# A change to a kernel

A Trainium2 kernel in raw Bass. Each change is traced through the code before it is run; then its result is given, and at the end why.

## The inputs

From the reference program:

~~~python
kernel_name = 'mk_adaln_d2_jaxref_r8_f4f94f'
~~~

The reference program's inputs, by name, type and shape:

~~~text
L0_attn_hidden_states: float32 [8, 512, 128]
L0_attn_Wq: float32 [128, 1024]
L0_attn_Wk: float32 [128, 256]
L0_attn_Wv: float32 [128, 256]
L0_attn_Wo: float32 [1024, 128]
L0_ffn_gate_w: float32 [8, 128]
L0_ffn_w1: float32 [8, 128, 512]
L0_ffn_w2: float32 [8, 512, 128]
L0_c: float32 [8, 128]
L0_wmod: float32 [128, 768]
L1_attn_w_q: float32 [128, 128]
L1_attn_w_k: float32 [128, 128]
L1_attn_w_v: float32 [128, 128]
L1_attn_w_o: float32 [128, 128]
L1_attn_rel_emb: float32 [65, 8]
L1_ffn_W1: float32 [8, 128, 512]
L1_ffn_b1: float32 [8, 512]
L1_ffn_W2: float32 [8, 512, 128]
L1_ffn_b2: float32 [8, 128]
L1_ffn_Wr: float32 [128, 8]
L1_ffn_br: float32 [8]
L1_c: float32 [8, 128]
L1_wmod: float32 [128, 768]
~~~

## The kernel

This version passes the check below. Parts that the changes do not touch are left out, as marked.

~~~python
from contextlib import ExitStack
import concourse.bass as bass
import numpy as np
from concourse import mybir
F32 = mybir.dt.float32
BF16 = mybir.dt.bfloat16
ALU = mybir.AluOpType
ACT = mybir.ActivationFunctionType
AX = mybir.AxisListType
P = 128
B, S, D = 8, 512, 128
NT = S // P
BANK = 512
H0, KV0, HD0 = 16, 4, 64
PAIRS = H0 // 2
H1, HD1 = 16, 8
RMAX = 32
NREL = RMAX + 1
CH = 16
NCH = P // CH
GRP = 4
E, F = 8, 512
FC = F // P
CAP = 2 * S // E
HALF = 4
EPS = 1e-5
# ... lines 27 to 30 left out
ARENA = 27360
# ... lines 32 to 46 left out
class Program:
# ... lines 48 to 52 left out
    def op(self, engine, wait, emit, *args, **kw):
# ... lines 54 to 57 left out
        self.queue[engine].append((waits, lambda e: emit(e, *args, **kw), token))
        self.last[engine] = token
        return token
    def pe(self, wait, emit, *args, **kw):
        return self.op("tensor", wait, emit, *args, **kw)
    def dve(self, wait, emit, *args, **kw):
        return self.op("vector", wait, emit, *args, **kw)
    def act(self, wait, emit, *args, **kw):
        return self.op("scalar", wait, emit, *args, **kw)
    def pool(self, wait, emit, *args, **kw):
        return self.op("gpsimd", [wait, self.last.get("gpsimd")], emit, *args, **kw)
    def dma_group(self, name):
        return DmaGroup(self.ctx.enter_context(self.nc.semaphore(name)))
    def dma(self, group, out, src, wait=(), engine="sync"):
        waits = [w for w in flat(wait) if w is not None]
        for w in waits:
            w.used = True
        group.count += 1
        self.queue[engine].append((waits, lambda e: e.dma_start(out, src).then_inc(group.sem, 16), None))
    def wait_only(self, engine, wait):
# ... lines 78 to 80 left out
        self.queue[engine].append((waits, None, None))
# ... lines 82 to 157 left out
SWAP = [p ^ 1 for p in range(32)]
# ... lines 159 to 163 left out
        "rope0": np.stack([np.tile(c0, (P // HD0, 1)), np.tile(s0, (P // HD0, 1))], 1),
# ... lines 165 to 188 left out
def build(nc, t, out):
    ctx = ExitStack()
    with ctx:
        prog = Program(nc, ctx)
        pe, dve, act, pool = prog.pe, prog.dve, prog.act, prog.pool
        def sb(name, shape, dt=F32):
            return ctx.enter_context(nc.sbuf_tensor(name, shape, dt))
        psum = ctx.enter_context(nc.psum_tensor("psum", [P, 8, BANK], F32))
        xT = sb("xT", [P, B * S])
        ffw = sb("ffw", [P, 2 * E * F])
        w1 = ffw[:, 0:E * F].rearrange("p (e f) -> p e f", e=E)
        w2 = ffw[:, E * F:2 * E * F].rearrange("p (e c d) -> p e c d", e=E, c=FC)
        arena = sb("arena", [P, ARENA])
        ident = sb("ident", [P, P])
        ident_bf = sb("ident_bf", [P, P], BF16)
        neg_ident = sb("neg_ident", [P, P], BF16)
        ones_bf = sb("ones_bf", [P, P], BF16)
        causal_f = sb("causal_f", [P, P])
        causal = sb("causal", [P, P], BF16)
        modc = sb("modc", [P, 2, B])
        mod_e = sb("mod_e", [P, 2, B])
        mod = sb("mod", [P, 2, 6, B])
        modg = sb("modg", [P, 2, 2, 2, B])
        prob = sb("prob", [P, 2, 4 * BANK])
        colmax = sb("colmax", [P, 2, BANK])
        rowmax = sb("rowmax", [P, 2, GRP])
        negmax = sb("negmax", [P, 2, GRP, P], BF16)
        hT = sb("hT", [P, 2, S])
        rope_a = sb("rope_a", [P, 2, S])
# ... lines 218 to 223 stand in the diff
        stats = sb("stats", [P, NT, 6])
        moments = sb("moments", [P, NT, 2])
        rstd = sb("rstd", [P, NT])
        minus_half = sb("minus_half", [P, NT])
        class Arena:
            at = 0
        def carve(shape, restart=False):
            if restart:
                Arena.at = 0
            n = int(np.prod(shape))
            a = arena[:, Arena.at:Arena.at + n]
            Arena.at += n
            assert Arena.at <= ARENA, Arena.at
            names = "abcd"[:len(shape)]
            if len(shape) == 1:
                return a
            return a.rearrange(f"p ({' '.join(names)}) -> p {' '.join(names)}",
                               **{k: v for k, v in zip(names, shape)})
        bank_free = [[] for _ in range(8)]
        def mm(wait, o, lhsT, rhs, start, stop=True):
            return pe(wait, matmul, o, lhsT, rhs, start=start, stop=stop,
                                               skip_group_check=True)
        def barrier():
# ... lines 247 to 302 stand in the diff
        t_silu = dve([t_e], tensor_tensor, modc[:, :, :], modc[:, :, :], mod_e[:, :, :], ALU.mult)
        for L in range(2):
            for j in range(6):
                t_mod = mm([t_silu, g_const], psum[:, 7, (L * 6 + j) * B:(L * 6 + j + 1) * B],
                           wmod[:, L, j * D:(j + 1) * D], modc[:, L, :], start=(L + j == 0))
        t_mod = dve([t_mod], tensor_copy,
            mod[:, :, :, :].rearrange("p a b c -> p (a b c)"), psum[:, 7, 0:12 * B])
        bank_free[7] = [t_mod]
        SH_A, SC_A, GA_A, SH_B, SC_B, GA_B = range(6)
        t_sc = [dve([t_mod], tensor_scalar, mod[:, :, j, :], mod[:, :, j, :], 1.0, None, ALU.add)
                for j in (SC_A, SC_B)]
        for n, j in enumerate((GA_A, GA_B)):
            g, sgn, mag = mod[:, :, j, :], modg[:, :, n, 0, :], modg[:, :, n, 1, :]
            t1 = dve([t_mod], tensor_scalar, sgn, g, 0.0, 2.0, ALU.is_ge, ALU.mult)
            t2 = dve([t1], tensor_scalar, sgn, sgn, -1.0, None, ALU.add)
            t3 = dve([t_mod], tensor_scalar, mag, g, -1.0, None, ALU.mult)
            t3 = dve([t3], tensor_tensor, mag, mag, g, ALU.max)
            t3 = dve([t3], tensor_scalar, mag, mag, 0.25, None, ALU.max)
# ... lines 321 to 335 stand in the diff
        AUX, CTX = 6, 7
        hT_free = [[], []]
        def tokens_from_xT(b, dst, wait):
            for n in range(NT):
                tk = pe([x_ready[b], bank_free[AUX]], transpose, psum[:, AUX, n * P:(n + 1) * P],
                        xT[:, b * S + n * P:b * S + (n + 1) * P], ident[:, :])
            tk = act([tk, wait], copy, dst, psum[:, AUX, :].rearrange("p (n d) -> p n d", n=NT))
            bank_free[AUX] = [tk]
            return tk
        def normalise(tok, wait):
            for n in range(NT):
                ts = dve([wait], bn_stats, stats[:, n, :], tok[:, n, :])
            for n in range(NT):
                ta = dve([ts], bn_aggr, moments[:, n, :], stats[:, n, :])
            tr = pool([ta], tensor_scalar, moments[:, :, 1], moments[:, :, 1], EPS, None, ALU.add)
            tr = pool([tr, t_mh], tensor_tensor, rstd[:, :], moments[:, :, 1], minus_half[:, :], ALU.pow)
            for n in range(NT):
                tx = dve([tr], tensor_scalar, tok[:, n, :], tok[:, n, :], moments[:, n, 0:1], rstd[:, n:n + 1],
                         ALU.subtract, ALU.mult)
            return tx
        def modulate(b, L, sc, sh, tok, wait, z):
            for n in range(NT):
                tk = pe([wait, bank_free[AUX]], transpose, psum[:, AUX, n * P:(n + 1) * P], tok[:, n, :], ident[:, :])
# ... lines 359 to 362 left out
        NU = H0 // GRP * NT
        def attention(scale, order, emit_scores, emit_values, side):
# ... lines 365 to 421 left out
            for f in side.get(len(st), []):
                f()
        def spread_steps(side, steps, first, last):
            for k, f in enumerate(steps):
                side.setdefault(first + k * (last - first + 1) // len(steps), []).append(f)
# ... lines 427 to 436 stand in the diff
            rotations.append((z, swap_and_add))
        def finish_rotations():
            while rotations:
                rotations.pop(0)[1]()
        def next_rotation():
            rot[0] += 1
            z = rot[0] % 2
            if any(y == z for y, _ in rotations):
                finish_rotations()
            return z
        def project0(b, w, finish):
            z = next_rotation()
# ... lines 449 to 455 stand in the diff
            z2 = b % 2
            tok = xn[:, b * NT:(b + 1) * NT, :]
            def stat():
                st0[b]["xn"] = normalise(tok, x_ready[b])
            def norm():
# ... lines 461 to 467 stand in the diff
                    return st0[b]["k"][kv]
                project0(b, wk[:, kv * P:(kv + 1) * P], fin)
            def value(half):
# ... lines 471 to 477 stand in the diff
            def query(p):
                def fin(w, z):
                    st0[b]["q"][p] = pool([w, q_free[z2]], tensor_tensor, qT[z2][:, p, :], rope_a[:, z, :],
# ... lines 481 to 488 stand in the diff
            rows = HALF * E
            pw, work, sel, eq, cum = (scratch[0:rows, k * S:(k + 1) * S] for k in range(5))
            top8, cnt = scratch[0:rows, 5 * S:5 * S + 8], scratch[0:rows, 5 * S + 8:5 * S + 9]
            v = {}
            def load():
# ... lines 494 to 505 left out
            def threshold():
                thr = top8[:, 7:8]
                t1 = dve([v["top"]], tensor_scalar, sel, pw, thr, None, ALU.is_gt)
                t2 = dve([v["top"]], tensor_scalar, eq, pw, thr, None, ALU.is_equal)
                t3 = dve([t1], tensor_reduce, cnt, sel, AX.X, ALU.add)
# ... lines 511 to 531 left out
        router_done, chosen = {}, {}
# ... lines 533 to 546 left out
        ctx_ready, wo_done = {}, {}
        def values0(u):
# ... lines 549 to 552 left out
            half, zp = g % 2, u["n"] % 2
            rows = slice(64 * half, 64 * half + 64)
# ... lines 555 to 557 left out
            def late():
                tr = dve([tc], reciprocal, ctx_sum[:, 1, zp, :], ctx_sum[:, 1, zp, :])
# ... lines 560 to 564 left out
            if half:
                u["late"] = late
            if u["n"] % NU == NU - 1:
                kv_free[z2] = [tk]
            return tk
        def finish0(b):
# ... lines 571 to 577 stand in the diff
                tx = dve([tk, mod_ready], scalar_tensor_tensor, xT[:, cols], psum[:, AUX, 0:P],
                         mod[:, 0, GA_A, b:b + 1], xT[:, cols], ALU.mult, ALU.add)
                bank_free[AUX] = [tx]
                x_ready[b] = x_ready[b] + [tx]
            def stat():
                tk = tokens_from_xT(b, tok, [])
                st0[b]["xn2"] = normalise(tok, tk)
            def norm():
# ... lines 586 to 611 stand in the diff
                side[b * NU + 8].append(prepare0(b + 2)[0])
        order0 = [(g + m, i, k0) for g in range(0, KV0, 2) for two in (((3, 0), (1, 4)), ((2, 0), (0, 4)))
                  for m in range(2) for i, k0 in two]
# ... lines 615 to 631 stand in the diff
        fold = carve([8, P])
        rope1 = carve([2, S])
        wq1, wk1, wv1, wo1 = (carve([D]) for _ in range(4))
        band = carve([BAND_W])
        band_T = carve([NCH + 2, P])
# ... lines 637 to 641 left out
        g_iota = prog.dma_group("d_iota")
        prog.dma(g_iota, iota, t["iota"])
        prog.dma(g_iota, iota_col, t["iota_col"])
        prog.dma(g_ff0, w1, t["L0_w1"].rearrange("e d f -> d e f"))
        prog.dma(g_ff0, w2, t["L0_w2"].rearrange("e (c p) d -> p e c d", p=P))
        for dst, src in ((wq1, "w_qT"), (wk1, "w_kT"), (wv1, "w_vT"), (wo1, "w_oT"), (fold, "fold"),
# ... lines 648 to 694 stand in the diff
            gate_ready[half] = tg
        rounds = [(x, hb) for hb in range(2) for x in range(E)]
        hid_free, hid_ready = [[], []], {}
        def up0(r):
            x, hb = rounds[r]
            for c in range(FC):
# ... lines 701 to 705 left out
        def down0(r):
            x, hb = rounds[r]
            z, ky = r % 2, 4 + r % 2
            for s in range(4):
                for c in range(FC):
                    tk = mm([hid_ready[r, c], bank_free[ky]], psum[:, ky, s * P:(s + 1) * P],
                            hid[:, z, c, s * CAP:(s + 1) * CAP], w2[:, x, c, :],
                            start=(s == 0 and c == 0), stop=(c == FC - 1))
            hid_free[z] = [tk]
            ty = dve([tk, gate_ready[hb]], tensor_tensor,
                     xin[:, x, 4 * hb:4 * hb + 4, :], psum[:, ky, :].rearrange("p (s d) -> p s d", s=4),
# ... lines 717 to 724 stand in the diff
        for r in range(E):
# ... lines 726 to 740 stand in the diff
        def band_keys(c):
            if c >= NCH:
                return slice(P - RMAX, P)
            first, last = max(CH * c - RMAX, 0), CH * (c + 1)
            return slice(first // 64 * 64, -(-last // 32) * 32)
        def band_slice(c):
            e0 = BAND_E0 - CH * c if c < NCH else BAND_E0 - P - CH * (c - NCH)
            return band[:, e0:e0 + P]
        for c in range(NCH + 2):
            k = c // 4
            tk = pe([t_band], transpose, psum[:, k, (c % 4) * P:(c % 4 + 1) * P], band_slice(c), ident[:, :])
        for k, n in ((0, 4), (1, 4), (2, NCH + 2 - 8)):
# ... lines 753 to 805 stand in the diff
        parts_dram = nc.dram_tensor("qk_parts", (B, 2, P, 3, S), BF16, kind="Internal").ap()
        stack_need = {}
        part_free = [[], []]
        rest_free, xn1_free, ctx1_free, v_free, gm_free = [[]], [[]], [[]], [[]], [[]]
        stack_free, qx_free = [[], []], [[], []]
        qx_ready = {}
        def prepare1(b):
            zb = b % 2
            def load():
                st1[b]["tok"] = tokens_from_xT(b, xn1, xn1_free[0])
            def stat():
                st1[b]["xn"] = normalise(xn1, st1[b]["tok"])
            def norm():
                tk, st1[b]["h"] = modulate(b, 1, SC_A, SH_A, xn1, st1[b]["xn"], zb)
                xn1_free[0] = [tk]
            def make(which):
                w, order, stack = ((wk1, PARTS_K, k_st), (wq1, PARTS_Q, q_st))[which]
                z = next_rotation()
                tk = mm([st1[b]["h"], g_w1, bank_free[AUX]], psum[:, AUX, :], w, hT[:, zb, :], True)
                tr = act([tk, raw_free[z]], copy, raw[:, z, :], psum[:, AUX, :])
                bank_free[AUX] = [tr]
                def fin(wait, z):
                    if which == 0:
                        ta = dve([wait, t_r0, rest_free[0]], scalar_tensor_tensor, rest, rope_a[:, z, :],
                                 rel0_col[:, 0:1], raw[:, z, :], ALU.add, ALU.add)
                    else:
                        ta = pool([wait, rest_free[0]], tensor_tensor, rest, rope_a[:, z, :], raw[:, z, :], ALU.add)
                    t1 = act([ta, part_free[which]], copy, part[:, which, 0, :], rest)
                    t2 = pool([t1], tensor_tensor, rest, rest, part[:, which, 0, :], ALU.subtract)
                    t3 = act([t2], copy, part[:, which, 1, :], rest)
                    t4 = pool([t3], tensor_tensor, part[:, which, 2, :], rest, part[:, which, 1, :], ALU.subtract)
                    rest_free[0] = [t4]
                    g_out = g_parts[which]
                    prog.dma(g_out, parts_dram[b, which], part[:, which, :, :], wait=[t4])
                    written = g_out.so_far()
                    part_free[which] = [written]
                    for r, pp in enumerate(order):
                        row = 64 * zb + HD1 * r
                        prog.dma(g_st[zb][which], stack[row:row + HD1, :, :],
                                 parts_dram[b, which, :, pp, :].rearrange("(h d) s -> d h s", h=H1),
                                 wait=[written, stack_free[zb]])
                    stack_need[b, which] = g_st[zb][which].so_far()
# ... lines 848 to 853 stand in the diff
                tk = mm([st1[b]["h"], g_w1, bank_free[AUX]], psum[:, AUX, n * P:(n + 1) * P],
                        hT[:, zb, n * P:(n + 1) * P], wv1, start=(n == 0))
            hT_free[zb] = [tk]
            for n in range(NT):
                tv = dve([tk, t_v1, v_free[0]], tensor_tensor, head_cols(n, 0),
                         psum[:, AUX, n * P:(n + 1) * P].rearrange("p (a h d) -> p a h d", a=2, h=8),
                         rel0_row.unsqueeze(1).unsqueeze(1).to_broadcast([P, 2, 8, HD1]), ALU.add)
            bank_free[AUX] = [tv]
            st1[b]["v"] = tv
        def expand(b, h):
            z, r0 = (h // GRP) % 2, 64 * (b % 2)
# ... lines 865 to 871 stand in the diff
        order1 = [(g, i, k0) for g in range(H1 // GRP) for i, k0 in ((3, 0), (1, 4), (2, 0), (0, 4))]
        def scores1(u):
            b, g, i, k0 = u["b"], u["g"], u["i"], u["k0"]
            z, r0 = g % 2, 64 * (b % 2)
            for j in range(i + 1):
# ... lines 877 to 880 left out
            mm([consts_ready], psum[:, k0 + i, :], ident_bf[:, :],
               causal[:, :].unsqueeze(1).to_broadcast([P, GRP, P]), False)
            ahead = u["n"] + NT
            if ahead < B * NU:
                expand(ahead // NU, ahead % NU)
            for c in list(range(NCH)) + ([NCH, NCH + 1] if i else []):
# ... lines 887 to 893 stand in the diff
                    stack_free[b % 2] = [tk]
            return tk
        def values1(u):
            b, g, i, z = u["b"], u["g"], u["i"], u["n"] % 2
            pz = prob[:, z, :]
# ... lines 899 to 908 left out
            first = g % 2 == 0 and i == order1[0][1]
# ... lines 910 to 917 left out
            if g % 2 == 1 and i == order1[-1][1]:
                rows = slice(64 * (g // 2), 64 * (g // 2) + 64)
# ... lines 920 to 922 left out
                def late():
                    tr = dve([tc], reciprocal, ctx_sum[:, 1, 0, :], ctx_sum[:, 1, 0, :])
# ... lines 925 to 932 left out
        def finish1(b):
            tk = mm([st1[b]["ctx"], g_w1, bank_free[AUX]], psum[:, AUX, :], wo1, ctx1T, True)
            ctx1_free[0] = [tk]
            cols = slice(b * S, (b + 1) * S)
            tx = dve([tk], scalar_tensor_tensor, xT[:, cols], psum[:, AUX, :], mod[:, 1, GA_A, b:b + 1], xT[:, cols],
# ... lines 938 to 944 stand in the diff
                side.setdefault(b * NU, []).append(lambda b=b: value1(b))
                side.setdefault(b * NU + 3, []).append(lambda b=b: finish1(b - 1))
            if b + 1 < B:
                spread_steps(side, prepare1(b + 1), b * NU, b * NU + 5)
        attention(HD1 ** -0.5, order1, scores1, values1, side)
        barrier()
        hid = carve([2, FC, S], restart=True)
# ... lines 952 to 959 left out
        top = carve([NT, 8])
# ... lines 961 to 963 left out
        xn1 = carve([NT, D])
# ... lines 965 to 970 left out
        hid_free, hid_ready, acc_free, rwT_free, out_free = [[], []], {}, [[], []], [[], []], [None, None]
# ... lines 972 to 1028 left out
        def after2(b):
# ... lines 1030 to 1039 left out
            def store():
# ... lines 1041 to 1047 left out
                prog.dma(g_o, out_v[:, b * NT:(b + 1) * NT, :], out_tok[:, zb, :, :], wait=[to])
# ... lines 1049 to 1074 left out
        side = {}
# ... lines 1076 to 1092 left out
        prog.wait_only("sync", stores)
# ... lines 1094 to 1119 left out
~~~

## The check

Each version is built for the chip and then run in the instruction-level simulator with its race detector on. The run must end, and the outputs must be finite and agree with the reference within bounds. A version can fail by a data race, a semaphore race, a deadlock, NaN or inf, wrong values, a read of memory that it has not written, or a refusal by the build. The simulator fills memory that was never written with NaN and refuses most reads of bytes that still belong to an earlier tile. The race detector takes semaphore waits and drains, with what follows from them, as order. Queue order serves between TensorE's matmuls and transposes, except in the row-tile case below; on another engine it does not order a compute instruction's write after an earlier compute instruction's read, whatever the distance. It also counts as data races, when nothing orders them, two engines on one PSUM bank and 32-partition quadrant, reads included; two matmuls from different row tiles of one tiling mode into one bank and quadrant; and two Pool instructions in which different Q7 cores both read or both write the same 16 partitions, the cores being counted from each operand's start partition. A wait on an engine's compute instruction covers its earlier compute instructions. Most reads of SBUF or PSUM bytes last written under another tensor's name are refused, padding included.

## Change 1, to the kernel above

~~~diff
--- before.py
+++ after.py
@@ -218,6 +218,9 @@
         rope_b = sb("rope_b", [P, 2, S])
         raw = sb("raw", [P, 2, S])
         ctx_sum = sb("ctx_sum", [P, 2, 2, BANK])
+        gmax = sb("gmax", [P, NT])
+        gsum = sb("gsum", [P, NT])
+        gexp = sb("gexp", [P, NT, E])
         prob_tok = sb("prob_tok", [P, NT, B, E])
         pos_bf = sb("pos_bf", [HALF * E, 2, S], BF16)
         posT = sb("posT", [P, NT, B * E])
@@ -247,56 +250,52 @@
             ends = [prog.last[e] for e in ENGINES if e in prog.last]
             for e in ENGINES:
                 prog.wait_only(e, ends)
-        g_const, g_x, g_w0, g_ff0 = (prog.dma_group(n) for n in ("d_const", "d_x", "d_w0", "d_ff0"))
+        g_const, g_x0, g_x, g_w0, g_wo, g_ff0 = (
+            prog.dma_group(n) for n in ("d_const", "d_x0", "d_x", "d_w0", "d_wo", "d_ff0"))
         g_w1, g_ff1 = (prog.dma_group(n) for n in ("d_w1", "d_ff1"))
         xn = carve([B * NT, D], restart=True)
+        wo = carve([PAIRS, D])
+        gate = carve([E])
+        ctxT = carve([PAIRS, S])
+        attention_at = Arena.at
         wq = carve([D * H0 * HD0 // P])
         wk = carve([KV0 * P])
         wv = carve([KV0 * HD0])
-        wo = carve([PAIRS, D])
-        gate = carve([E])
         rope0 = carve([2, S])
-        gmax = carve([NT])
-        gsum = carve([NT])
-        gexp = carve([NT, E])
         kq = ffw[:, :]
         qT = [carve([PAIRS, S]), kq[:, 0:PAIRS * S].rearrange("p (a s) -> p a s", a=PAIRS)]
         kq = kq[:, PAIRS * S:].rearrange("p (c a s) -> p c a s", c=2, a=KV0)
         k_even = [carve([KV0, S]), kq[:, 0, :, :]]
         k_odd = [carve([KV0, S]), kq[:, 1, :, :]]
         v_ones = [carve([NT, KV0, P]) for _ in range(2)]
-        ctxT = carve([PAIRS, S])
         select_at = Arena.at
         assert select_at + 5 * S + 9 <= ARENA
         wmod = ctxT.rearrange("p a s -> p (a s)")[:, 0:12 * D].rearrange("p (a s) -> p a s", a=2)
+        x_tok = t["x"].rearrange("b (n p) d -> p (b n) d", p=P)
+        prog.dma(g_x0, xn[:, 0:NT, :], x_tok[:, 0:NT, :])
         prog.dma(g_const, ident[:, :], t["ident"])
-        prog.dma(g_const, causal_f[:, :], t["causal"])
         prog.dma(g_const, modc[:, 0, :], t["L0_cT"])
         prog.dma(g_const, modc[:, 1, :], t["L1_cT"])
         prog.dma(g_const, wmod[:, 0, :], t["L0_wmod"])
         prog.dma(g_const, wmod[:, 1, :], t["L1_wmod"])
-        prog.dma(g_const, rope0, t["rope0"])
-        x_tok = t["x"].rearrange("b (n p) d -> p (b n) d", p=P)
-        for h in range(2):
-            n = B * NT // 2
-            prog.dma(g_x, xn[:, h * n:(h + 1) * n, :], x_tok[:, h * n:(h + 1) * n, :])
-        prog.dma(g_w0, wq, t["Wq"])
         for c in range(2):
             prog.dma(g_w0, wk.rearrange("p (k c d) -> p k c d", k=KV0, c=2)[:, :, c, :],
                      t["Wk"].rearrange("p (k d) -> p k d", k=KV0))
+        prog.dma(g_w0, rope0, t["rope0"])
+        prog.dma(g_w0, wq, t["Wq"])
         prog.dma(g_w0, wv, t["Wv"])
+        prog.dma(g_x, causal_f[:, :], t["causal"])
+        prog.dma(g_x, xn[:, NT:B * NT, :], x_tok[:, NT:B * NT, :])
         wo_src = t["Wo"].rearrange("(m half a c p) d -> m half p c a d", m=KV0 // 2, half=2, a=2, c=2)
         for m in range(KV0 // 2):
             for half in range(2):
                 for c in range(2):
-                    prog.dma(g_w0, wo[half * HD0:(half + 1) * HD0, 4 * m + 2 * c:4 * m + 2 * c + 2, :],
+                    prog.dma(g_wo, wo[half * HD0:(half + 1) * HD0, 4 * m + 2 * c:4 * m + 2 * c + 2, :],
                              wo_src[m, half, :, c])
-        prog.dma(g_w0, gate, t["gateT"])
+        prog.dma(g_wo, gate, t["gateT"])
         t_ones = dve([], memset, ones_bf[:, :], 1.0)
         t_ident = dve([g_const], tensor_copy, ident_bf[:, :], ident[:, :])
         t_nid = dve([], tensor_scalar, neg_ident[:, :], ident[:, :], -1.0, None, ALU.mult)
-        t_causal = dve([], tensor_copy, causal[:, :], causal_f[:, :])
-        consts_ready = [t_ones, t_ident, t_nid, t_causal]
         t_e = act([g_const], activation, mod_e[:, :, :], modc[:, :, :], ACT.Exp, scale=-1.0)
         t_e = dve([t_e], tensor_scalar, mod_e[:, :, :], mod_e[:, :, :], 1.0, None, ALU.add)
         t_e = dve([t_e], reciprocal, mod_e[:, :, :], mod_e[:, :, :])
@@ -321,15 +320,20 @@
             t_g = dve([t2, t3], tensor_tensor, g, sgn, mag, ALU.mult)
             t_sc.append(t_g)
         mod_ready = t_sc
+        t_causal = dve([g_x], tensor_copy, causal[:, :], causal_f[:, :])
+        consts_ready = [t_ones, t_ident, t_nid, t_causal]
         t_mh = pool([], memset, minus_half[:, :], -0.5)
-        t_kz = [pool([], memset, a, v) for z in range(2) for a, v in (
-            (k_even[z][64:128, :, :], 0.0), (k_odd[z][0:64, :, :], 0.0), (v_ones[z][:, :, :, HD0:P], 1.0))]
+        t_kz = {}
+        def constant_parts(z):
+            t_kz[z] = [pool([], memset, a, v) for a, v in (
+                (k_even[z][64:128, :, :], 0.0), (k_odd[z][0:64, :, :], 0.0), (v_ones[z][:, :, :, HD0:P], 1.0))]
+        constant_parts(0)
         x_ready = [[] for _ in range(B)]
-        for b in range(B):
+        def transpose_x(b):
             k = b % 4
             for n in range(NT):
-                tk = pe([g_x, g_const, bank_free[k]], transpose,
-                    psum[:, k, n * P:(n + 1) * P], xn[:, b * NT + n, :], ident[:, :])
+                tk = pe([g_x if b else g_x0, g_const, bank_free[k]], transpose,
+                        psum[:, k, n * P:(n + 1) * P], xn[:, b * NT + n, :], ident[:, :])
             tk = act([tk], copy, xT[:, b * S:(b + 1) * S], psum[:, k, :])
             bank_free[k] = [tk]
             x_ready[b] = [tk]
@@ -427,10 +431,10 @@
         st0 = [dict(k={}, q={}, v={}) for _ in range(B)]
         raw_free, rope_free = [[], []], [[], []]
         rot, rotations = [0], []
-        def rotate_into(wait_raw, z, table, wait_table, finish):
-            ma = pool([wait_raw, wait_table, rope_free[z]], tensor_tensor, rope_a[:, z, :], raw[:, z, :],
+        def rotate_into(wait_raw, z, table, wait_table, finish, mult=pool):
+            ma = mult([wait_raw, wait_table, rope_free[z]], tensor_tensor, rope_a[:, z, :], raw[:, z, :],
                       table[:, 0, :], ALU.mult)
-            mb = pool([], tensor_tensor, rope_b[:, z, :], raw[:, z, :], table[:, 1, :], ALU.mult)
+            mb = pool([wait_raw, wait_table, rope_free[z]], tensor_tensor, rope_b[:, z, :], raw[:, z, :], table[:, 1, :], ALU.mult)
             def swap_and_add():
                 sw = dve([mb], stream_shuffle, raw[:, z, :], rope_b[:, z, :], SWAP)
                 rope_free[z] = raw_free[z] = [finish([ma, sw], z)]
@@ -449,7 +453,7 @@
             tk = mm([st0[b]["h"], g_w0, bank_free[AUX]], psum[:, AUX, :], w, hT[:, 0, :], True)
             tr = act([tk, raw_free[z]], copy, raw[:, z, :], psum[:, AUX, :])
             bank_free[AUX] = [tr]
-            rotate_into(tr, z, rope0, g_const, finish)
+            rotate_into(tr, z, rope0, g_w0, finish, pool if b else dve)
             return tk
         kv_free, q_free = [[], []], [[], []]
         def prepare0(b):
@@ -461,7 +465,7 @@
                 _, st0[b]["h"] = modulate(b, 0, SC_A, SH_A, tok, st0[b]["xn"], 0)
             def key(kv):
                 def fin(w, z):
-                    pool([w, kv_free[z2], t_kz], tensor_tensor, k_even[z2][0:64, kv, :], rope_a[0:64, z, :],
+                    pool([w, kv_free[z2], t_kz[z2]], tensor_tensor, k_even[z2][0:64, kv, :], rope_a[0:64, z, :],
                          raw[0:64, z, :], ALU.add)
                     st0[b]["k"][kv] = pool([], tensor_tensor, k_odd[z2][64:128, kv, :], rope_a[64:128, z, :],
                                            raw[64:128, z, :], ALU.add)
@@ -471,7 +475,7 @@
                 for n in (2 * half, 2 * half + 1):
                     tk = mm([st0[b]["h"], g_w0, bank_free[AUX]], psum[:, AUX, (n % 2) * 256:(n % 2 + 1) * 256],
                             hT[:, 0, n * P:(n + 1) * P], wv, start=(n % 2 == 0))
-                tv = act([tk, kv_free[z2], t_kz], copy, v_ones[z2][:, 2 * half:2 * half + 2, :, 0:HD0],
+                tv = act([tk, kv_free[z2], t_kz[z2]], copy, v_ones[z2][:, 2 * half:2 * half + 2, :, 0:HD0],
                          psum[:, AUX, :].rearrange("p (n k d) -> p n k d", n=2, k=KV0))
                 bank_free[AUX] = [tv]
                 st0[b]["v"] = tv
@@ -481,8 +485,7 @@
                                           raw[:, z, :], ALU.add)
                     return st0[b]["q"][p]
                 tk = project0(b, wq[:, p * P:(p + 1) * P], fin)
-                if p == PAIRS - 1:
-                    hT_free[0] = [tk]
+                hT_free[0] = [tk]
             return ([stat, norm] + [lambda kv=kv: key(kv) for kv in range(KV0)] +
                     [lambda h=h: value(h) for h in range(2)] + [lambda p=p: query(p) for p in range(PAIRS)])
         def select(half, scratch):
@@ -571,7 +574,7 @@
             tok = xn[:, b * NT:(b + 1) * NT, :]
             def out_proj(i):
                 for p in range(PAIRS):
-                    tk = mm([ctx_ready[b, i], g_w0, bank_free[AUX]], psum[:, AUX, 0:P], wo[:, p, :],
+                    tk = mm([ctx_ready[b, i], g_wo, bank_free[AUX]], psum[:, AUX, 0:P], wo[:, p, :],
                             ctxT[:, p, i * P:(i + 1) * P], start=(p == 0))
                 wo_done[b, i] = tk
                 cols = slice(b * S + i * P, b * S + (i + 1) * P)
@@ -586,26 +589,32 @@
                 _, st0[b]["h2"] = modulate(b, 0, SC_B, SH_B, tok, st0[b]["xn2"], 1)
             def router():
                 for n in range(NT):
-                    tk = mm([st0[b]["h2"], g_w0, bank_free[AUX]], psum[:, AUX, n * E:(n + 1) * E],
+                    tk = mm([st0[b]["h2"], g_wo, bank_free[AUX]], psum[:, AUX, n * E:(n + 1) * E],
                             hT[:, 1, n * P:(n + 1) * P], gate, start=(n == 0))
                 hT_free[1] = [tk]
-                t1 = act([tk], copy, gexp, psum[:, AUX, 0:NT * E].rearrange("p (n e) -> p n e", n=NT))
+                t1 = act([tk], copy, gexp[:, :, :], psum[:, AUX, 0:NT * E].rearrange("p (n e) -> p n e", n=NT))
                 bank_free[AUX] = [t1]
-                t1 = dve([t1], tensor_reduce, gmax, gexp, AX.X, ALU.max)
-                t1 = dve([t1], tensor_tensor, gexp, gexp, gmax.unsqueeze(2).to_broadcast([P, NT, E]), ALU.subtract)
-                t1 = act([t1], activation, gexp, gexp, ACT.Exp)
-                t1 = dve([t1], tensor_reduce, gsum, gexp, AX.X, ALU.add)
-                t1 = dve([t1], reciprocal, gsum, gsum)
-                router_done[b] = dve([t1], tensor_tensor, prob_tok[:, :, b, :], gexp, gsum.unsqueeze(2).to_broadcast([P, NT, E]),
+                t1 = dve([t1], tensor_reduce, gmax[:, :], gexp[:, :, :], AX.X, ALU.max)
+                t1 = dve([t1], tensor_tensor, gexp[:, :, :], gexp[:, :, :], gmax[:, :].unsqueeze(2).to_broadcast([P, NT, E]), ALU.subtract)
+                t1 = act([t1], activation, gexp[:, :, :], gexp[:, :, :], ACT.Exp)
+                t1 = dve([t1], tensor_reduce, gsum[:, :], gexp[:, :, :], AX.X, ALU.add)
+                t1 = dve([t1], reciprocal, gsum[:, :], gsum[:, :])
+                router_done[b] = dve([t1], tensor_tensor, prob_tok[:, :, b, :], gexp[:, :, :], gsum[:, :].unsqueeze(2).to_broadcast([P, NT, E]),
                          ALU.mult)
             return [lambda i=i: out_proj(i) for i in (3, 1, 2, 0)] + [stat, norm, router]
-        side = {-1: prepare0(0) + prepare0(1)[0:1], B * NU: finish0(B - 1)}
+        stat, norm, *first = prepare0(0)
+        keys, values, queries = first[0:KV0], first[KV0:KV0 + 2], first[KV0 + 2:]
+        transpose_x(0)
+        side = {-1: [stat, norm, keys[0], queries[0], queries[1], keys[1], queries[2], queries[3]] + values +
+                [lambda: [transpose_x(b) for b in range(1, B)], lambda: constant_parts(1), prepare0(1)[0]]}
+        for k, f in enumerate(keys[2:] + queries[4:]):
+            side.setdefault(k, []).append(f)
         for b in range(B):
             if b:
                 for k, f in zip((0, 0, 1, 2, 3, 5, 6), finish0(b - 1)):
                     side.setdefault(b * NU + k, []).append(f)
             if b + 1 < B:
-                spread_steps(side, prepare0(b + 1)[1:], b * NU, b * NU + NU - 4)
+                spread_steps(side, prepare0(b + 1)[1:], b * NU + (0 if b else 3), b * NU + NU - 4)
             if b == HALF + 1:
                 spread_steps(side, select(0, arena[:, select_at:select_at + 5 * S + 9]), b * NU, (b + 2) * NU - 1)
             if b + 2 < B:
@@ -615,17 +624,20 @@
         attention(HD0 ** -0.5, order0, scores0, values0, side)
         barrier()
         xn = carve([B * NT, D], restart=True)
-        parts = carve([2, 3, S // 2]).bitcast(BF16)
+        hid = carve([2, FC, 4 * CAP])
+        assert Arena.at <= attention_at
+        Arena.at = attention_at
         onehot = carve([NT * E * CAP]).bitcast(BF16).rearrange("p (z n e c) -> p z n e c", z=2, n=NT, e=E)
         xin = carve([E, B, CAP])
-        hid = carve([2, FC, 4 * CAP])
         BACKS = 4
-        back = hid.rearrange("p a b c -> p (a b c)")[:, 0:BACKS * S].rearrange("p (a s) -> p a s", a=BACKS)
+        back = arena[:, attention_at:attention_at + BACKS * S].rearrange("p (a s) -> p a s", a=BACKS)
         slot_gate = carve([B, E])
         iota = carve([P])
         iota_col = carve([1])
         prob_parts = carve([3 * NT * B * E // 2]).bitcast(BF16).rearrange("p (n b e c) -> p n b e c", n=NT, b=B, e=E)
         prob_rest = rope_a[:, 0, 0:NT * B * E].rearrange("p (n b e) -> p n b e", n=NT, b=B)
+        parts = [a[:, :, :].rearrange("p a s -> p (a s)").bitcast(BF16)[:, 0:3 * S].rearrange("p (c s) -> p c s", c=3)
+                 for a in (rope_b, raw)]
         tables_at = ARENA - TABLES1
         assert Arena.at <= tables_at
         Arena.at = tables_at
@@ -648,47 +660,49 @@
                          (rope1, "rope1"), (band, "band"), (chunk_mask, "chunk_mask"), (spread_f, "spread")):
             prog.dma(g_w1, dst, t[src])
         prog.dma(g_w1, rel0_row, t["rel_emb"][0:1, :].partition_broadcast(P))
-        t1 = act([], copy, prob_parts[:, :, :, :, 0], prob_tok[:, :, :, :])
-        t2 = pool([t1], tensor_tensor, prob_rest, prob_tok[:, :, :, :], prob_parts[:, :, :, :, 0], ALU.subtract)
-        t3 = act([t2], copy, prob_parts[:, :, :, :, 1], prob_rest)
-        prob_split = pool([t3], tensor_tensor, prob_parts[:, :, :, :, 2], prob_rest, prob_parts[:, :, :, :, 1],
-                          ALU.subtract)
-        oh_free, part_free, gather_done = [[], []], [[], []], []
-        xin_ready, gate_ready = [[], []], [None, None]
-        def gather(b):
+        def split_prob(half):
+            bs = slice(half * HALF, (half + 1) * HALF)
+            tok, rest = prob_tok[:, :, bs, :], prob_rest[:, :, bs, :]
+            h, m, l = (prob_parts[:, :, bs, :, c] for c in range(3))
+            t1 = act([router_done[(half + 1) * HALF - 1]], copy, h, tok)
+            t2 = pool([t1], tensor_tensor, rest, tok, h, ALU.subtract)
+            t3 = act([t2], copy, m, rest)
+            prob_split[half] = pool([t3], tensor_tensor, l, rest, m, ALU.subtract)
+        oh_free, part_free = [[], []], [[], []]
+        xin_ready, gate_ready, prob_split = [[], []], [None, None], [None, None]
+        gather_in = {}
+        def before_gather(b):
             z, half = b % 2, b // HALF
             tok = xn[:, b * NT:(b + 1) * NT, :].rearrange("p n d -> p (n d)")
-            t1 = act([part_free[z]], copy, parts[:, z, 0, :], tok)
-            t2 = pool([t1], tensor_tensor, tok, tok, parts[:, z, 0, :], ALU.subtract)
-            t3 = act([t2], copy, parts[:, z, 1, :], tok)
-            t_parts = pool([t3], tensor_tensor, parts[:, z, 2, :], tok, parts[:, z, 1, :], ALU.subtract)
+            t1 = act([part_free[z], st0[b]["h2"]], copy, parts[z][:, 0, :], tok)
+            t2 = pool([t1], tensor_tensor, tok, tok, parts[z][:, 0, :], ALU.subtract)
+            t3 = act([t2], copy, parts[z][:, 1, :], tok)
+            t_parts = pool([t3], tensor_tensor, parts[z][:, 2, :], tok, parts[z][:, 1, :], ALU.subtract)
             for n in range(NT):
                 oh_ready = dve([chosen[half], g_iota, oh_free[z]], tensor_tensor, onehot[:, z, n, :, :],
                                iota.unsqueeze(1).to_broadcast([P, E, CAP]),
                                posT[:, n, b * E:(b + 1) * E].unsqueeze(2).to_broadcast([P, E, CAP]), ALU.is_equal)
+            gather_in[b] = [t_parts, oh_ready]
+        def gather(b):
+            z, half = b % 2, b // HALF
             for q in range(2):
                 k = 2 * z + q
                 for n in range(NT):
                     for c in range(3):
-                        tk = mm([oh_ready, t_parts, bank_free[k]], psum[:, k, :], parts[:, z, c, n * P:(n + 1) * P],
+                        tk = mm([gather_in[b], bank_free[k]], psum[:, k, :], parts[z][:, c, n * P:(n + 1) * P],
                                 onehot[:, z, n, 4 * q:4 * q + 4, :], start=(n + c == 0))
-                xin_dst = xin[:, 4 * q:4 * q + 4, b, :]
-                xin_src = psum[:, k, :].rearrange("p (x c) -> p x c", x=4)
-                scale, shift = mod[:, 0, SC_B, b:b + 1], mod[:, 0, SH_B, b:b + 1]
-                if q:
-                    te = dve([tk], tensor_scalar, xin_dst, xin_src, scale, shift, ALU.mult, ALU.add)
-                else:
-                    te = act([tk], activation, xin_dst, xin_src, ACT.Identity, scale=scale, bias=shift)
+                te = act([tk], activation, xin[:, 4 * q:4 * q + 4, b, :],
+                         psum[:, k, :].rearrange("p (x c) -> p x c", x=4), ACT.Identity,
+                         scale=mod[:, 0, SC_B, b:b + 1], bias=mod[:, 0, SH_B, b:b + 1])
                 bank_free[k] = [te]
                 xin_ready[half].append(te)
             part_free[z] = [tk]
             kg = 4 + z
             for x in range(E):
                 for n in range(NT):
-                    tk = mm([oh_ready, prob_split, bank_free[kg]], psum[:, kg, 3 * x:3 * x + 3],
+                    tk = mm([prob_split[half], bank_free[kg]], psum[:, kg, 3 * x:3 * x + 3],
                             onehot[:, z, n, x, :], prob_parts[:, n, b, x, :], start=(x + n == 0))
             oh_free[z] = [tk]
-            gather_done[:] = [tk]
             tg = dve([tk], tensor_reduce, slot_gate[:, b, :], psum[:, kg, 0:3 * E].rearrange("p (x c) -> p x c", x=E),
                      AX.X, ALU.add)
             bank_free[kg] = [tg]
@@ -717,8 +731,18 @@
                      slot_gate[:, 4 * hb:4 * hb + 4, x].unsqueeze(2).to_broadcast([P, 4, D]), ALU.mult)
             bank_free[ky] = [ty]
             return ty
+        last_steps = finish0(B - 1)
+        for f in last_steps[0:4]:
+            f()
+        split_prob(0)
+        before_gather(0)
         for b in range(HALF):
+            if b + 1 < HALF:
+                before_gather(b + 1)
+            for f in last_steps[4 + b:5 + b]:
+                f()
             gather(b)
+        hid_free = [[wo_done[B - 1, 0]], [wo_done[B - 1, 0]]]
         choose = select(1, prob[:, :, :].rearrange("p a b -> p (a b)"))
         choose.pop(0)()
         up0(0)
@@ -726,15 +750,34 @@
             if r + 1 < E:
                 up0(r + 1)
             down0(r)
-            for f in choose[r * len(choose) // E:(r + 1) * len(choose) // E]:
+            for f in choose[r * len(choose) // (E - 1):(r + 1) * len(choose) // (E - 1)]:
                 f()
+        split_prob(1)
+        before_gather(HALF)
         for b in range(HALF, B):
+            if b + 1 < B:
+                before_gather(b + 1)
             gather(b)
         up0(E)
         for r in range(E, 2 * E):
             if r + 1 < 2 * E:
                 up0(r + 1)
             y_ready = down0(r)
+        tk_rounds = y_ready
+        PARTS_K, PARTS_Q = (0, 0, 1, 1, 0, 2), (0, 1, 0, 1, 2, 0)
+        ROWS = HD1 * len(PARTS_K)
+        k_st = carve([H1 * S // 2], restart=True).bitcast(BF16).rearrange("p (h s) -> p h s", h=H1)
+        q_st = carve([H1 * S // 2]).bitcast(BF16).rearrange("p (h s) -> p h s", h=H1)
+        ctx1T = carve([S])
+        gm = carve([GRP, P])
+        Arena.at = attention_at
+        qx = [carve([GRP, S])]
+        part = carve([2, 3, S // 2]).bitcast(BF16)
+        v_head = carve([NT, H1, P])
+        qx.append(carve([GRP, S]))
+        assert Arena.at <= tables_at
+        rest = ctx_sum[:, 0, 1, :]
+        xn1 = ctx_sum[:, 1, 1, :].rearrange("p (n d) -> p n d", n=NT)
         t_spread = dve([g_w1], tensor_copy, spread, spread_f)
         t_r0 = dve([g_w1], tensor_copy, rel0_col, band[:, 0:1])
         t_band = dve([t_r0], tensor_scalar, band, band, rel0_col[:, 0:1], None, ALU.subtract)
@@ -753,53 +796,9 @@
             t_bt = dve([tk], tensor_copy, band_T[:, 4 * k:4 * k + n, :],
                        psum[:, k, 0:n * P].rearrange("p (c q) -> p c q", c=n))
             bank_free[k] = [t_bt]
-        v_head = arena[:, 0:NT * H1 * P].rearrange("p (n h c) -> p n h c", n=NT, h=H1)
-        t_vz = pool([gather_done], memset, v_head.rearrange("p a b c -> p (a b c)"), 0.0)
         def head_cols(n, first):
             a = v_head[:, n, 0, first:first + HD1]
             return bass.AP(a.tensor, a.offset, [list(a.ap[0]), [8 * P, 2], [P + HD1, 8], [1, HD1]])
-        t_v1 = [pool([t_vz], memset, head_cols(n, 64), 1.0) for n in range(NT)]
-        back_ready, back_free = {}, [hid_free for _ in range(BACKS)]
-        def slots_of_tokens(r):
-            kb, z, rows = r % 4, r % BACKS, HALF * E
-            tk = mm([chosen[r // rows], bank_free[kb]], psum[:, kb, :],
-                    ident_bf[0:rows, r % rows:r % rows + 1].to_broadcast([rows, P]), pos_bf[:, r // rows, :], start=True)
-            back_ready[r] = dve([tk, back_free[z], g_iota], tensor_scalar, back[:, z, :], psum[:, kb, :],
-                                iota_col[:, 0:1], None, ALU.is_equal)
-            bank_free[kb] = [back_ready[r]]
-        for r in range(BACKS - 1):
-            slots_of_tokens(r)
-        for b in range(B):
-            ko = 4 + b % 2
-            for x in range(E):
-                r = b * E + x
-                if r + BACKS - 1 < B * E:
-                    slots_of_tokens(r + BACKS - 1)
-                tk = mm([back_ready[r], y_ready, bank_free[ko]], psum[:, ko, :], xin[:, x, b, :],
-                        back[:, r % BACKS, :], start=(x == 0), stop=(x == E - 1))
-                back_free[r % BACKS] = [tk]
-            cols = slice(b * S, (b + 1) * S)
-            tx = dve([tk], scalar_tensor_tensor,
-                xT[:, cols], psum[:, ko, :], mod[:, 0, GA_B, b:b + 1], xT[:, cols], ALU.mult, ALU.add)
-            bank_free[ko] = [tx]
-            x_ready[b] = [tx]
-        barrier()
-        PARTS_K, PARTS_Q = (0, 0, 1, 1, 0, 2), (0, 1, 0, 1, 2, 0)
-        ROWS = HD1 * len(PARTS_K)
-        Arena.at = NT * H1 * P
-        k_st = carve([H1 * S // 2]).bitcast(BF16).rearrange("p (h s) -> p h s", h=H1)
-        q_st = carve([H1 * S // 2]).bitcast(BF16).rearrange("p (h s) -> p h s", h=H1)
-        qx = carve([2, GRP, S])
-        part = carve([2, 3, S // 2]).bitcast(BF16)
-        ctx1T = carve([S])
-        gm = carve([GRP, P])
-        assert Arena.at <= tables_at
-        rest = ctx_sum[:, 0, 1, :]
-        xn1 = ctx_sum[:, 1, 1, :].rearrange("p (n d) -> p n d", n=NT)
-        prog.dma(g_ff1, w1, t["L1_W1"].rearrange("e d f -> d e f"))
-        prog.dma(g_ff1, w2, t["L1_W2"].rearrange("e (c p) d -> p e c d", p=P))
-        def cols4(a, c):
-            return a.rearrange("p (h q) -> p h q", h=GRP)[:, :, c * CH:(c + 1) * CH]
         st1 = [dict() for _ in range(B)]
         g_st = [[prog.dma_group(f"d_stack{w}{z}") for w in "kq"] for z in range(2)]
         g_parts = [prog.dma_group(f"d_parts{w}") for w in "kq"]
@@ -848,6 +847,43 @@
                     return ta
                 rotate_into(tr, z, rope1, g_w1, fin)
             return [load, stat, norm, lambda: make(0), lambda: make(1)]
+        ahead = prepare1(0)
+        stack_free[0] = stack_free[1] = [tk_rounds]
+        back_ready, back_free = {}, [oh_free for _ in range(BACKS)]
+        def slots_of_tokens(r):
+            kb, z, rows = r % 4, r % BACKS, HALF * E
+            tk = mm([chosen[r // rows], bank_free[kb]], psum[:, kb, :],
+                    ident_bf[0:rows, r % rows:r % rows + 1].to_broadcast([rows, P]), pos_bf[:, r // rows, :], start=True)
+            back_ready[r] = dve([tk, back_free[z], g_iota], tensor_scalar, back[:, z, :], psum[:, kb, :],
+                                iota_col[:, 0:1], None, ALU.is_equal)
+            bank_free[kb] = [back_ready[r]]
+        for r in range(BACKS - 1):
+            slots_of_tokens(r)
+        for b in range(B):
+            ko = 4 + b % 2
+            for x in range(E):
+                r = b * E + x
+                if r + BACKS - 1 < B * E:
+                    slots_of_tokens(r + BACKS - 1)
+                tk = mm([back_ready[r], y_ready, bank_free[ko]], psum[:, ko, :], xin[:, x, b, :],
+                        back[:, r % BACKS, :], start=(x == 0), stop=(x == E - 1))
+                back_free[r % BACKS] = [tk]
+            cols = slice(b * S, (b + 1) * S)
+            tx = dve([tk], scalar_tensor_tensor,
+                xT[:, cols], psum[:, ko, :], mod[:, 0, GA_B, b:b + 1], xT[:, cols], ALU.mult, ALU.add)
+            bank_free[ko] = [tx]
+            x_ready[b] = [tx]
+            for f in ahead[b:b + 1]:
+                f()
+                finish_rotations()
+        barrier()
+        prog.dma(g_ff1, w1, t["L1_W1"].rearrange("e d f -> d e f"))
+        prog.dma(g_ff1, w2, t["L1_W2"].rearrange("e (c p) d -> p e c d", p=P))
+        t_vz = [dve([], memset, v_head[:, 0:NT // 2, :, :].rearrange("p a b c -> p (a b c)"), 0.0),
+                pool([], memset, v_head[:, NT // 2:NT, :, :].rearrange("p a b c -> p (a b c)"), 0.0)]
+        t_v1 = [pool([t_vz], memset, head_cols(n, 64), 1.0) for n in range(NT)]
+        def cols4(a, c):
+            return a.rearrange("p (h q) -> p h q", h=GRP)[:, :, c * CH:(c + 1) * CH]
         def value1(b):
             zb = b % 2
             for n in range(NT):
@@ -865,7 +901,7 @@
             tk = mm([stack_need[b, 1], t_spread, bank_free[AUX]], psum[:, AUX, :], spread[r0:r0 + ROWS, :],
                     q_st[r0:r0 + ROWS, h, :], True)
             qx_ready[b, h] = dve([tk, qx_free[z]], tensor_tensor,
-                                 qx[:, z, h % GRP, :].rearrange("p (i q) -> p i q", i=NT),
+                                 qx[z][:, h % GRP, :].rearrange("p (i q) -> p i q", i=NT),
                                  psum[:, AUX, :].rearrange("p (i q) -> p i q", i=NT),
                                  chunk_mask.unsqueeze(1).to_broadcast([P, NT, P]), ALU.mult)
             bank_free[AUX] = [qx_ready[b, h]]
@@ -887,7 +923,7 @@
                 k, cc = (k0 + i, c) if c < NCH else (k0 + i - 1, c - NCH)
                 keys = band_keys(c)
                 tk = mm([[qx_ready[b, GRP * g + h] for h in range(GRP)], t_band], cols4(psum[keys, k, :], cc),
-                        band_slice(c)[:, keys], qx[:, z, :, i * P + cc * CH:i * P + (cc + 1) * CH], False)
+                        band_slice(c)[:, keys], qx[z][:, :, i * P + cc * CH:i * P + (cc + 1) * CH], False)
             if i == order1[-1][1]:
                 qx_free[z] = [tk]
                 if g == NU // NT - 1:
@@ -938,7 +974,7 @@
                      ALU.mult, ALU.add)
             bank_free[AUX] = [tx]
             x_ready[b] = [tx]
-        side = {-1: prepare1(0) + [lambda: value1(0)] + [lambda h=h: expand(0, h) for h in range(GRP)],
+        side = {-1: [lambda: value1(0)] + [lambda h=h: expand(0, h) for h in range(GRP)],
                 B * NU: [lambda: finish1(B - 1)]}
         for b in range(B):
             if b:
~~~

### Trace

**Step 1. The hunks in order.**
- SBUF: `gmax`, `gsum` and `gexp` become tensors of their own.
- Arena: `wo`, `gate` and `ctxT` move below `attention_at`. New groups `g_x0` and `g_wo`. DMA order changes, and `causal` and `rope0` change group.
- `t_kz` becomes a dict by slot. `transpose_x(b)` becomes a function.
- `rotate_into` gains `mult=pool`, and `project0` passes `dve` for batch 0.
- `hT_free[0]` is set by every query.
- Router and out projection wait `g_wo`.
- `side[-1]` is reordered, batch 0's remaining projections go to steps 0 and up, and the rest of batch 1's preparation starts at step 3.
- MoE phase: `hid` lies over `wo`/`gate`/`ctxT`, `back` over `onehot`, and `parts` over `rope_b` and `raw`. `finish0(7)` moves behind the barrier. `before_gather` and `split_prob` are new.
- Layer 1: buffers are re-carved, `prepare1(0)` is interleaved with the scatter, and `qx` becomes a list.

**Step 2. Space.** Attention phase: 4096 + 1024 + 8 + 4096 = 9224 = `attention_at`. Then wq 1024, wk 512, wv 256, rope0 1024, qT 4096, k_even 2048, k_odd 2048 and v_ones 4096 give `select_at` = 24328. Adding 2569 gives 26897 ≤ 27360.

SBUF per partition in bytes: xT 16384, ffw 32768, arena 109440 (158592). ident 512, three bf16 tiles 768, causal_f 512, causal 256 (160640). modc, mod_e, mod, modg 768 (161408). prob 16384, colmax 4096, rowmax 32, negmax 2048 (183968). hT, rope_a, rope_b, raw 16384 (200352). ctx_sum 8192, prob_tok 1024, pos_bf 2048, posT 1024 (212640). stats, moments, rstd, minus_half 160 (212800). The new tensors add 16 + 16 + 128, giving 212960. The Trainium skill's SBUF page leaves 224 − 16 = 208 KiB = 212992, so 32 bytes remain. Padding of small tensors is not printed, so this is a tight fit with no shown refusal.

**Step 3. MoE arena.** xn and hid reach 8192 ≤ 9224. From 9224: onehot to 13320, xin to 21512, slot_gate 21576, iota 21704, iota_col 21705, prob_parts 22089. The earlier layout needed more below the same `tables_at`, so the assertion holds.

**Step 4. Does `hid` overwrite `wo` or `gate` while they are in use?** `last_steps[0:4]` are the out projections. Trips b=0, 1, 2 run stat, norm and router, and b=3 takes an empty slice. The router matmuls read `gate` before `up0(0)` on the PE queue. The writer of `hid` should wait on an up0 matmul, but that line is left out. `hid_free` also names `wo_done[B - 1, 0]`, the last out projection.

**Step 5. `parts`, `back`, prob split.** `a[...]` is 1024 fp32 = 2048 bf16, cut to 1536 = 3 × 512, which fits. `before_gather(2)` is emitted after `gather(0)`, so it sees `part_free[0]` and `oh_free[0]`. `before_gather(4)` sees those of gather(2). `split_prob(1)` waits `router_done[7]`. `back` covers onehot z=0, words 9224 to 11272, and `back_free` is `oh_free`, which holds gathers 6 and 7. With E − 1 = 7 divisions, the `choose` slices end exactly at r=6. These all close.

**Step 6. The rotation on two engines.** Batch 0 passes `dve`:
`ma = mult([wait_raw, wait_table, rope_free[z]], tensor_tensor, rope_a[:, z, :], raw[:, z, :], ...)`
so the DVE reads `raw[:, z]`. `mb` runs on Pool and its own three waits were written out, so its inputs are ready. Then comes
`sw = dve([mb], stream_shuffle, raw[:, z, :], rope_b[:, z, :], SWAP)`,
a DVE write of the same `raw[:, z]`. What orders `ma`'s read before that write? Earlier `ma` was a Pool instruction ahead of `mb`, and the wait on `mb` covered it. Now `ma` is on the DVE, and `mb` waits only for the act copy, `g_w0`, `rope_free` and the previous Pool instruction.

First trips: keys[0] takes z=1 with ma1 (DVE) and mb1 (Pool), and `finish_rotations` issues sw1 with the wait on mb1. Between ma1 and sw1 the DVE has nothing, and mb1 waits for an act copy. That copy waits for its matmul and for `raw_free[1]` = []. None of these follows from ma1's completion. The first instruction to wait on ma1 is `finish([ma, sw], z)`, which comes after sw1.

The check states that queue order on an engine other than TensorE does not order a write after an earlier read. ma1's read and sw1's write of `raw[:, 1, :]` are therefore unordered. The body of `op` is partly left out, but `pool` adds its own last token explicitly while `dve` adds none. The same holds for q0 and for all twelve batch 0 rotations.

**Step 7. `hT[:, 0]` shared by batches 0 and 1.** `keys[2:] + queries[4:]` has six entries: key 2 at step 0, key 3 at 1, then q4 at 2, q5 at 3, q6 at 4, q7 at 5. `spread_steps(side, prepare0(1)[1:], 3, 12)` spreads 15 entries by k*10//15, so norm and key 0 of batch 1 both land at step 3, after q5. norm calls `modulate(b, 0, ..., 0)`, which makes batch 1's slot 0 of `hT`. Batch 0's q6 and q7 then read `hT[:, 0, :]` at steps 4 and 5, holding batch 1's activations.

Is that a race? Key 0 of batch 1 sits ahead of q6 on the PE queue and waits `st0[1]["h"]`, so the order is fixed and the values are simply wrong. Pairs 6 and 7 of batch 0 (heads 12 to 15) get queries from batch 1. This is a second fault, finite and deterministic.

**Step 8. Remaining places.** `transpose_x` for b≥1 waits `g_x` and uses banks 1, 2, 3, 0 and so on with `bank_free`. `causal` is converted after `g_x`. wmod in `ctxT` is read by PE long before context writes. In layer 1, raw is written by an act copy waiting on a matmul that follows gather(7) on PE, which orders the `parts` reads. The two `v_head` memsets are both in `t_vz`. `stack_free` is given `tk_rounds`, covering the reads of xn and hid.

**Step 9. Weighing.** Two faults stand. The unordered DVE read and write of `raw` occurs in the very first rotation, in every schedule, and the race detector meets it before attention starts. The wrong queries of batch 0 would show only in the compared outputs. The SBUF margin of 32 bytes is a lesser risk. The forecast is a data race on `raw[:, z, :]` between `ma` and `sw`.

Verdict before the run: it fails with a data race (chance of passing: 4 in 100).

### Result

The version was refused by the build.

~~~text
AssertionError: ran out of SBUF while allocating tensor stats (dt.float32[128, 4, 6]); need 96B, have 0B (base=229344, top=229344)
  line 1153, in kernel: build(nc, t, out)
  line 227, in build: stats = sb("stats", [P, NT, 6])
  line 195, in sb: return ctx.enter_context(nc.sbuf_tensor(name, shape, dt))
~~~

## Trying a fix

`stats` needs 96 bytes; base and top both stand at 229344, leaving 0. `gmax`, `gsum` and `gexp` set this off: 16, 16 and 128 bytes, likely padded to 32, 32 and 128, 192 in all. `stats`, `moments`, `rstd` and `minus_half` likely need the same 192. Step 2's 32-byte margin missed padding and other reservations.

The repair must free that space; shrinking `ARENA` would squeeze the layer 1 tables. `causal_f` is idle after `t_causal`, so its words can hold the router values. Layer 1's carve has the same slip: it ends at 23048, where 23040 was known to fit. Dropping the 8-word restart gap, and moving `back` down by `E`, restores 23040. Steps 6 and 7 supply two further faults, mended too: `sw` lacks a wait on `ma`, and batch 1's `norm` precedes queries 6 and 7.

~~~diff
--- before.py
+++ after.py
@@ -219,7 +219,7 @@
         raw = sb("raw", [P, 2, S])
         ctx_sum = sb("ctx_sum", [P, 2, 2, BANK])
-        gmax = sb("gmax", [P, NT])
-        gsum = sb("gsum", [P, NT])
-        gexp = sb("gexp", [P, NT, E])
+        gmax = causal_f[:, 0:NT]
+        gsum = causal_f[:, NT:2 * NT]
+        gexp = causal_f[:, 2 * NT:2 * NT + NT * E].rearrange("p (n e) -> p n e", n=NT)
         prob_tok = sb("prob_tok", [P, NT, B, E])
         pos_bf = sb("pos_bf", [HALF * E, 2, S], BF16)
@@ -437,5 +437,5 @@
             mb = pool([wait_raw, wait_table, rope_free[z]], tensor_tensor, rope_b[:, z, :], raw[:, z, :], table[:, 1, :], ALU.mult)
             def swap_and_add():
-                sw = dve([mb], stream_shuffle, raw[:, z, :], rope_b[:, z, :], SWAP)
+                sw = dve([ma, mb], stream_shuffle, raw[:, z, :], rope_b[:, z, :], SWAP)
                 rope_free[z] = raw_free[z] = [finish([ma, sw], z)]
             rotations.append((z, swap_and_add))
@@ -609,5 +609,5 @@
                 [lambda: [transpose_x(b) for b in range(1, B)], lambda: constant_parts(1), prepare0(1)[0]]}
         for k, f in enumerate(keys[2:] + queries[4:]):
-            side.setdefault(k, []).append(f)
+            side.setdefault(k // 2, []).append(f)
         for b in range(B):
             if b:
@@ -631,5 +631,5 @@
         xin = carve([E, B, CAP])
         BACKS = 4
-        back = arena[:, attention_at:attention_at + BACKS * S].rearrange("p (a s) -> p a s", a=BACKS)
+        back = arena[:, attention_at - E:attention_at - E + BACKS * S].rearrange("p (a s) -> p a s", a=BACKS)
         slot_gate = carve([B, E])
         iota = carve([P])
@@ -771,5 +771,4 @@
         ctx1T = carve([S])
         gm = carve([GRP, P])
-        Arena.at = attention_at
         qx = [carve([GRP, S])]
         part = carve([2, 3, S // 2]).bitcast(BF16)
~~~

SBUF returns to the passing kernel's total. The router writes `causal_f` only after DVE work queued behind `t_causal`. `back` takes 9216 to 11264, `part` starts at 11264, and layer 1 ends at 23040. Waiting on `ma` orders the shuffle; `k // 2` ends batch 0's projections at step 2, before batch 1's `norm` at step 3. The remaining risk is a race in the reordered phases or a hidden use of `causal_f`, so passing is somewhat likelier than not. Chance of passing: 62 in 100.

The patched version passed the check.

The run confirms that the patched version allocates and passes the check; it was not run on a chip. The patch cures the refusal by reusing `causal_f`. No run tested alone the `ma` wait, `k // 2` or the 8-word shift of `back` and `qx`. For later batches `ma` is a Pool instruction that the wait on `mb` already covers. `k // 2` gives up spreading batch 0's six remaining projections over six steps.

## Why change 1 failed

The deciding rule is the builder's limit in the message: the named SBUF tensors, with `arena` as one of them, must all fit beside the reserved bytes. Before the change the three router buffers were slices of `arena` and cost nothing beyond it, which protected the last four tensors. On the rounded count, and with the 0 B that the message reports, the old kernel filled the space exactly, so any further named tensor would be refused.

On a chip. The build refuses this version, so no program exists and nothing reaches a chip.

The trace in hindsight. Step 2 went wrong. Its raw sum, 212960 B, is right, but it set this against 208 KiB, found 32 bytes and closed with "a tight fit with no shown refusal". It named the padding of small tensors but counted none, and it assumed that nothing else is reserved. Rounding `gmax`, `gsum`, `rstd` and `minus_half` from 16 B to 32 B, which is likely, adds 64 B. The total is then 213024, over 212992. That does not yet explain a refusal as early as `stats`: up to there this count comes to 212832 and leaves 160 B, where the message has 0 B, so 160 B more are padded or reserved in ways that are not printed. Step 9 called this "a lesser risk", though an allocation refusal precedes any race.

Step 3 checked the MoE arena's assertions only, not layer 1's later carve. `TABLES1` is not printed, so whether its 8 extra words would have fitted stays open: the patched version removed them, and no run tried them.

In Step 6 the unordered read and write hold for the first rotations, but "all twelve" goes too far. Batch 1's `normalise` is emitted after `queries[2]` and `queries[3]`; its Pool instructions wait on DVE work behind both `ma`, and its last DVE instructions wait on Pool. That orders the shuffles of these two, unless left-out lines of `attention` emit them before it. Step 7 holds, given that the left-out body of `modulate` writes the slot of `hT` that its last argument names. The build stopped before either could show, and the patched version mends both, so no run shows either fault by itself.

To carry over. When a change moves small buffers out of an arena into tensors of their own in a nearly full SBUF, sum the allocations with each one rounded up to 32 B, and do not take a margin of a few dozen bytes as proof that they fit, since other bytes may be reserved. A refusal by the build comes before any race.
